# A change to a kernel

A Trainium2 kernel in raw Bass. Each change is traced through the code before it is run; then its result is given, and at the end why.

## The inputs

From the reference program:

~~~python
kernel_name = 'mk_seq_preln_d2_jaxref_r8_bd11f4'
~~~

The reference program's inputs, by name, type and shape:

~~~text
L0_attn_x: float32 [4, 256, 256]
L0_attn_Wqkv: float32 [256, 384]
L0_attn_bqkv: float32 [384]
L0_attn_Wout: float32 [256, 256]
L0_attn_bout: float32 [256]
L0_ffn_gate_w: float32 [32, 256]
L0_ffn_Wg: float32 [32, 256, 96]
L0_ffn_Wu: float32 [32, 256, 96]
L0_ffn_Wd: float32 [32, 96, 256]
L0_ffn_cWg: float32 [16, 256, 128]
L0_ffn_cWu: float32 [16, 256, 128]
L0_ffn_cWd: float32 [16, 128, 256]
L1_attn_w_in: float32 [256, 256]
L1_attn_b_in: float32 [256]
L1_attn_fm_in_w: float32 [1024, 256]
L1_attn_fm_conv_w: float32 [512, 4]
L1_attn_fm_conv_b: float32 [512]
L1_attn_fm_xproj_w: float32 [160, 512]
L1_attn_fm_dt_w: float32 [512, 128]
L1_attn_fm_dt_b: float32 [512]
L1_attn_fm_A_log: float32 [512, 16]
L1_attn_fm_D: float32 [512]
L1_attn_fm_out_w: float32 [256, 512]
L1_attn_bm_in_w: float32 [1024, 256]
L1_attn_bm_conv_w: float32 [512, 4]
L1_attn_bm_conv_b: float32 [512]
L1_attn_bm_xproj_w: float32 [160, 512]
L1_attn_bm_dt_w: float32 [512, 128]
L1_attn_bm_dt_b: float32 [512]
L1_attn_bm_A_log: float32 [512, 16]
L1_attn_bm_D: float32 [512]
L1_attn_bm_out_w: float32 [256, 512]
L1_attn_ln_g: float32 [256]
L1_attn_ln_b: float32 [256]
L1_attn_w_out: float32 [256, 256]
L1_attn_b_out: float32 [256]
L1_ffn_lut: float32 [16]
L1_ffn_gate_idx: int32 [688, 256]
L1_ffn_up_idx: int32 [688, 256]
L1_ffn_down_idx: int32 [256, 688]
~~~

## The kernel

This version passes the check below. Parts that the changes do not touch are left out, as marked.

~~~python
from contextlib import ExitStack
import numpy as np
import concourse.bass as bass
from concourse import mybir
ALU = mybir.AluOpType
ACT = mybir.ActivationFunctionType
AX = mybir.AxisListType
F32 = mybir.dt.float32
F32R = mybir.dt.float32r
U32 = mybir.dt.uint32
I32 = mybir.dt.int32
P = 128
# ... lines 13 to 25 left out
NEXP, TOPK, INTER = 32, 4, 96
# ... lines 27 to 34 left out
DI, DS, DCONV, DTR = 512, 16, 4, 128
DB = DI // P
# ... lines 37 to 82 left out
def constants(c, g):
    nc = c.nc
    s_set, s_const = c.sem("s_set"), c.sem("s_const")
    with nc.Block() as block:
        @block.gpsimd
        def _(e):
            e.memset(g.ident[:, :], 0.0).then_inc(s_set, 1)
# ... lines 90 to 92 left out
            e.affine_select(out=g.ident[:, :], in_=g.ident[:, :], compare_op=ALU.not_equal, fill=1.0,
                            base=0, pattern=[[-1, P]], channel_multiplier=1).then_inc(s_const, 1)
            e.wait_ge(s_const, 2)
def layernorm(c, g, name, src, feat, loads=None, beside=None, xn=None, table=None):
    nc = c.nc
    sem = lambda n: c.sem(f"{name}_{n}")
    s_stat, s_aggr, s_var, s_sd, s_r, s_xn, s_tp, s_ev = map(sem, "stat aggr var sd r xn tp ev".split())
    with ExitStack() as ctx:
# ... lines 101 to 106 left out
        with nc.Block() as block:
            @block.sync
            def _(e):
# ... lines 110 to 112 left out
            def _(e):
# ... lines 114 to 121 left out
                e.tensor_scalar(var, mv[:, :, 1], EPS, None, ALU.add).then_inc(s_var, 1)
# ... lines 123 to 129 left out
                e.tensor_scalar(q, q, -0.5, 1.5, ALU.mult, ALU.add).then_inc(s_r, 1)
# ... lines 131 to 139 left out
            def _(e):
# ... lines 141 to 147 left out
            def _(e):
                for k in range(KC):
                    for n in range(NB):
                        e.wait_ge(s_xn, n + 1)
                        e.transpose(ps[:, k, n * P:(n + 1) * P], xn[:, n, k * P:(k + 1) * P],
                                    g.ident[:, :]).then_inc(s_tp, 1)
def attention(c, g, wt, beside):
# ... lines 155 to 161 left out
    s_mx, s_pe, s_ri, s_x = c.counters("at_", "mx pe ri x", nc.vector)
# ... lines 163 to 166 left out
    with ExitStack() as ctx:
# ... lines 168 to 175 left out
        only = c.sb(ctx, "only", [P, 2])
# ... lines 177 to 197 left out
        bank = [t % 4 if t < FIRST + 8 else 1 for t in range(len(pieces))]
# ... lines 199 to 221 left out
        with nc.Block() as block:
            @block.sync
            def _(e):
                beside()
            @block.gpsimd
            def _(e):
# ... lines 228 to 231 left out
                for part in range(2):
                    for again in range(2):
                        to = selk[:, part, :, :].rearrange("p r (a s d) -> p r a s d", a=2, s=4)
                        e.tensor_copy(to[:, :, :, 2 * part + again, :], g.ident[0:KV, 0:KV].rearrange(
                            "p (r a d) -> p r a d", a=2, d=HD)).then_inc(s_se, 1)
                for part in range(2):
                    for again in range(2):
                        to = selq[:, part, :, :].rearrange("p r (a s d) -> p r a s d", a=2, s=4)
                        e.tensor_copy(to[:, :, :, 2 * again + part, :], g.ident[:, :].rearrange(
                            "p (r a d) -> p r a d", a=2, d=HD)).then_inc(s_se, 1)
                e.wait_ge(wt.at_in, wt.at_n)
                e.tensor_tensor(g.x[:, :, :], g.x[:, :, :],
                                wt.bout[:, :].unsqueeze(1).broadcast_to([P, NB, D]), ALU.add).then_inc(s_xb, 1)
# ... lines 245 to 276 left out
            def _(e):
# ... lines 278 to 285 left out
                def pack(t):
# ... lines 287 to 289 left out
                    if what == "v":
                        e.wait_ge(s_v, 1)
                        for n in range(NB):
                            mm = e.transpose(at[:, n * KV:(n + 1) * KV], vT[KV:P, n * P:(n + 1) * P],
                                             g.ident[KV:P, KV:P])
                    elif what == "k":
                        _, p, h = pieces[t]
                        e.matmul(at, selk[:, 0, p, :], kh[:, half(h)], start=True, stop=False)
                        mm = e.matmul(at, selk[:, 1, p, :], kl[:, half(h)], start=False, stop=True)
                    else:
                        _, p, h, j = pieces[t]
# ... lines 301 to 323 left out
                def turn(n, u, s):
# ... lines 325 to 328 left out
                    for kb in range(QB):
                        for gg in range(GROUPS):
                            mm = e.transpose(tps[:, kb, gg, :], prob[:, u % NP, gg, kb * P:(kb + 1) * P],
                                             g.ident[:, :])
# ... lines 333 to 376 left out
            def _(e):
                def unpack(t):
# ... lines 379 to 382 left out
                    if what == "k":
                        _, p, h = pieces[t]
# ... lines 385 to 387 left out
                    else:
                        _, p, h, j = pieces[t]
# ... lines 390 to 394 left out
                e.scalar_tensor_tensor(kl[:, :], kps, wt.bkv[0:KV, 0:1], kh[:, :].bitcast(F32), ALU.add,
                                       ALU.subtract).then_inc(s_kl, 1)
                for i in range(KC):
                    e.wait_ge(s_qh, i + 1)
                    e.scalar_tensor_tensor(ql[:, i, :], qps[i], wt.bq[:, i:i + 1], qh[:, i, :].bitcast(F32), ALU.add,
# ... lines 400 to 403 left out
                def maximum(n, u, s):
                    e.wait_ge(s_sc, START + n + 1)
                    e.tensor_reduce(mx[:, u, :], sps[:, u % 2, :, :], AX.X, ALU.max, negate=True).then_inc(s_mx, 1)
# ... lines 407 to 414 left out
                def residual(q, qb):
                    e.wait_ge(s_op, START + q + 1)
                    xs = g.x[:, bass.ds(q, 1), :].rearrange("p a d -> p (a d)")
                    e.tensor_tensor(xs, mps[:, 0:D], xs, ALU.add).then_inc(s_x, 1)
# ... lines 419 to 433 left out
            def _(e):
                def unpack(t):
# ... lines 436 to 439 left out
                    if what == "k":
                        _, p, h = pieces[t]
# ... lines 442 to 446 left out
                    else:
                        _, p, h, j = pieces[t]
# ... lines 449 to 465 left out
                def exps(n, u, s):
                    e.wait_ge(s_mx, START + n + 1)
# ... lines 468 to 489 left out
def experts(c, g, dram, wt, ctx):
# ... lines 491 to 499 left out
    s_g, s_u, s_d = c.counters("ex_", "g u d", nc.tensor)
# ... lines 501 to 538 left out
    with nc.Block() as block:
        @block.sync
        def _(e):
# ... lines 542 to 571 left out
        def _(e):
# ... lines 573 to 610 left out
        def _(e):
# ... lines 612 to 614 left out
            e.tensor_scalar(var, mv[:, :, 1], EPS, None, ALU.add).then_inc(s_var, 1)
# ... lines 616 to 624 left out
            e.tensor_scalar(q, q, -0.5, 1.5, ALU.mult, ALU.add).then_inc(s_r, 1)
# ... lines 626 to 653 left out
            e.tensor_reduce(rsm[:, 0, :], me[:, :, :], AX.X, ALU.add).then_inc(s_sm, 1)
# ... lines 655 to 660 left out
            pair = cw[:, :, 0:NEXP].rearrange("p n (c a) -> p n c a", a=2)
            e.tensor_tensor(cw[:, :, NEXP:NCW], pair[:, :, :, 0], pair[:, :, :, 1], ALU.add).then_inc(s_pr, 1)
# ... lines 663 to 667 left out
            e.scalar_tensor_tensor(wt.b_out[:, :], wps[:, 1, :], float(D), wt.b_out[:, :], ALU.mult,
                                   ALU.add).then_inc(s_wo, 1)
# ... lines 670 to 674 left out
            def blocks(j):
                for k in range(K):
# ... lines 677 to 683 left out
                    e.wait_ge(s_u, START + n + 1)
# ... lines 685 to 698 left out
            for n in range(NB):
                e.wait_ge(s_yt, n // 2 + 1)
                yb = gps if n < NB // 2 else ups
                e.tensor_tensor(g.x[:, n, :], yb[:, (n % 4) * D:(n % 4 + 1) * D], g.x[:, n, :],
                                ALU.add).then_inc(s_yx, 1)
        @block.gpsimd
        def _(e):
# ... lines 706 to 712 left out
            with e.Fori(0, MOE_IT) as j:
                for k in range(K):
                    n, s = j * K + k, ESLOT[k]
                    for q in range(2):
# ... lines 717 to 719 left out
                        e.tensor_tensor(part, part, lt[:, q, :], ALU.add).then_inc(s_la, 1)
        @block.tensor
        def _(e):
# ... lines 723 to 730 left out
            def down(slot, wslot):
                for q in range(KC):
                    o = 2 * KC * P + q * P
                    for w, x in ((wh, ah), (wl, ah), (wh, al)):
                        for h in range(NH):
                            mm = e.matmul(yps[:, q, half(h)], w[:, wslot, o:o + P], x[:, slot, half(h)],
                                          start=False, stop=False, skip_group_check=True)
                mm.then_inc(s_d, 1)
            for k in range(KC):
                for n in range(NB):
                    e.wait_ge(s_xn, n + 1)
                    e.transpose(yps[:, k, n * P:(n + 1) * P], xn[:, n, k * P:(k + 1) * P],
                                g.ident[:, :]).then_inc(s_tp, 1)
# ... lines 744 to 755 left out
            for n in range(NB):
                mm = e.transpose(lps[:, n, :], lT[:, n * P:(n + 1) * P], g.ident[0:NEXP, 0:NEXP])
# ... lines 758 to 770 left out
            for n in range(NB):
                mm = e.transpose(ctps[:, n * P:(n + 1) * P], cw[:, n, :], g.ident[:, :])
                if n % (NB // NH) == NB // NH - 1:
                    mm.then_inc(s_ct, 1)
            rows(ups, 0, 1, s_u)
# ... lines 776 to 778 left out
            for q in range(KC):
                for h in range(NH):
                    mm = e.matmul(yps[:, q, half(h)], wh[:, ZW, 0:P], ah[:, ZA, half(h)], start=True, stop=False,
                                  skip_group_check=True)
            mm.then_inc(s_d, 2)
            def blocks(j):
                for k in range(K):
# ... lines 786 to 792 left out
                    if more:
                        rows(ups, after, 1, s_u)
# ... lines 795 to 798 left out
            e.wait_ge(s_ye, 1)
            e.wait_ge(s_yv, 1)
            for n in range(NB):
                yb = gps if n < NB // 2 else ups
                for q in range(KC):
                    o = (n % 4) * D + q * P
                    mm = e.transpose(yb[:, o:o + P], yT[:, q, n * P:(n + 1) * P], g.ident[:, :])
                if n % 2:
                    mm.then_inc(s_yt, 1)
NSEG = 4
NHS = HALF // SEQ
PSTEP = 2 * DS
SSTEP = 2 * PSTEP
STEPS = NSEG * SSTEP
# ... lines 813 to 818 stand in the diff
LPARTS = [slice(i * LUTW // 8, (i + 1) * LUTW // 8) for i in range(8)]
WPARTS = [slice(i * D, (i + 1) * D) for i in range(2 * DI // D)]
def in_turn(*programs):
    dues = [[next(p, NEVER), i, p] for i, p in enumerate(programs)]
    while (first := min(dues))[0] < NEVER:
        yield first[0]
        first[0] = next(first[2], NEVER)
class Side:
    def __init__(self, program):
        self.program, self.due = program, -1
    def advance(self, step):
        while self.due <= step:
            self.due = next(self.program, NEVER)
    def finish(self):
        self.advance(NEVER - 1)
def on_pool(n):
    return n % PSTEP % 7 in (1, 3, 5) and n % PSTEP < PSTEP - LATE
def pool_steps(n):
    full, part = divmod(n, PSTEP)
    return full * sum(on_pool(i) for i in range(PSTEP)) + sum(on_pool(i) for i in range(part))
def vector_steps(n):
    return n - pool_steps(n)
def place(n):
    pair = n // PSTEP
    return n // SSTEP, pair, 2 * (pair % 2) + n % 2, n % 2, n // 2
def summed(pair):
    order = []
    for n in range(pair * PSTEP, (pair + 1) * PSTEP):
        if not on_pool(n):
            order.append(n)
        if n - LATE >= pair * PSTEP and on_pool(n - LATE):
            order.append(n - LATE)
    return order
def mamba_weights(c, dram, dr, w):
    chunks = lambda n: dram[f"{dr}_{n}"].rearrange("(k p) n -> p k n", p=P)
# ... lines 854 to 867 left out
def mamba(c, g, dram, wt, ws, acc, hh, hl, sc):
# ... lines 869 to 876 left out
    s_xb, s_bcc, s_bc, s_xl, s_lr, s_dm, s_ab, s_e1, s_ln, s_mx, s_dt, s_dtc, s_u = map(
        sem, "xb bcc bc xl lr dm ab e1 ln mx dt dtc u".split())
    s_rb, s_rc = ([sem(f"row_{n}{i}") for i in range(w)] for n, w in (("b", BROWS), ("c", CROWS)))
    s_da, s_ub, s_sc, s_hv, s_hp, s_av, s_ap, s_sk, s_g, s_om, s_oa = map(
        sem, "da ub sc hv hp av ap sk g om oa".split())
    xi, sz, dt, u, raw, e1 = sc.xi, sc.sz, sc.dt, sc.u, sc.raw, sc.e1
    RB, RC, uB, hS, hV, hP = sc.RB, sc.RC, sc.uB, sc.hS, sc.hV, sc.hP
    with ExitStack() as ctx:
        ya = [c.ps(ctx, f"ya{i}", [P, HALF]) for i in range(2)]
        da = [c.ps(ctx, f"da{i}", [P, HALF]) for i in range(DABUF)]
        S0, S1, S2 = (c.ps(ctx, f"side{i}", [P, HALF]) for i in range(3))
        DTB = [S1, S0, S2, S2]
        LB = [S2, S0]
        OB = [S0, S2]
        XB = [S0, S1]
# ... lines 892 to 897 stand in the diff
                if i == 3:
                    yield
                mm = e.matmul(to[:, :], wp[:, q, m * P:(m + 1) * P], x[:, q, half_of(k)], start=i == 0,
                              stop=i == len(terms) - 1)
            mm.then_inc(done, 1)
        def x_tensor(e, k, m):
            if m:
                e.wait_ge(s_raw, DB * k + m)
            else:
                e.wait_ge(s_u, DB * (k - 1) + 2)
                e.wait_ge(s_dtc, DB * (k - 1) + 2)
                e.wait_ge(s_zc, DB * k)
            yield from in_rows(e, k, m, S0, s_x)
        def conv_tensor(e, k, m):
            if m == 0:
                e.wait_ge(s_dg, DB * PADC * (k // 2 + 1))
            e.wait_ge(s_nt, DB * (k - 1) + m + 1)
            for t in range(PADC):
                if t:
                    yield
                o = t if k < 2 else 2 * PADC - t
                mm = e.matmul(S1[:, :], sc.dg[:, m, t, :], raw[:, m % 2, :, o:o + SEQ], start=False, stop=t == PADC - 1,
                              skip_group_check=True)
            mm.then_inc(s_c, 1)
# ... lines 922 to 937 stand in the diff
                    e.wait_ge(s_raw, 2 * DB) if m == 0 else None
                    e.wait_ge(s_u, DB) if m == 1 else None
                    e.wait_ge(s_dtc, DB) if m == 1 else None
                    e.wait_ge(s_zc, DB * k + m - 1) if m >= 2 else None
                elif m == 0:
                    e.wait_ge(s_oa, KC * (k - 1))
                elif m < 3:
                    e.wait_ge(s_u, DB * k + m)
                    e.wait_ge(s_dtc, DB * k + m)
                else:
                    e.wait_ge(s_zc, DB * k + 1)
                for _ in in_rows(e, k, DB + m, GZ[k][m], s_z):
                    yield dues[m] + 1
                if m < DB - 1:
                    yield dues[m + 1]
        def rows_tensor(e, k, t0):
            e.wait_ge(sc.xp_in, 32 * (k // 2 + 1))
            e.wait_ge(s_xi, DB + k)
            e.wait_ge(s_cv, DB * k)
            for q in range(DB):
                mm = e.matmul(S1[0:2 * DS, :], sc.xp[:, q, DTR:DTR + 2 * DS], xi[:, k % 2, q, :], start=q == 0,
                              stop=q == DB - 1)
                if q == DB - 1:
                    mm.then_inc(s_xb, 1)
                yield t0 + q + 1
            e.wait_ge(s_raw, DB * (k + 1))
            if k == 1:
                e.wait_ge(s_zc, 2 * DB - 1)
            else:
                e.wait_ge(s_oa, KC * (k - 2) + 1)
            for q in range(DB):
                mm = e.matmul(S0[:, :], sc.xp[:, q, 0:DTR], xi[:, k % 2, q, :], start=q == 0, stop=q == DB - 1)
                if q == DB - 1:
                    mm.then_inc(s_xl, 1)
                yield t0 + DB + q + 1
        def dt_tensor(e, k, d):
            if d == 0:
                e.wait_ge(s_lr, k + 1)
                e.wait_ge(s_bcc, k + 1)
            elif d == 2:
                if k == 1:
                    e.wait_ge(s_wl, 2 * len(WPARTS))
                if k:
                    e.wait_ge(s_zc, DB * (k + 1))
            elif d == 3:
# ... lines 983 to 988 stand in the diff
                e.wait_ge(s_g, DB * (k + 1))
                e.wait_ge(s_raw, DB * min(k + 3, NSEG))
                e.wait_ge(s_zc, DB * (k + 2))
            else:
                e.wait_ge(s_u, DB * (k + 2))
                e.wait_ge(s_dtc, DB * (k + 2))
            for q in range(DB):
                mm = e.matmul(OB[m][:, :], w.out[:, q, m * P:(m + 1) * P], sz[:, k % 2, q, :], start=q == 0,
                              stop=q == DB - 1)
                if q == DB - 1:
                    mm.then_inc(s_om, 1)
                yield t0 + q + 1
        def last_out_tensor(e):
            k = NSEG - 1
# ... lines 1003 to 1006 left out
            for m in range(KC):
                for q in range(2):
                    e.matmul(LB[m][:, :], w.out[:, q, m * P:(m + 1) * P], sz[:, k % 2, q, :], start=q == 0, stop=False,
                             skip_group_check=True)
                    yield 49 + 2 * m + q
            yield NEVER - 1
            for q in range(2, DB):
                e.wait_ge(s_g, DB * k + q + 1)
                for m in range(KC):
                    mm = e.matmul(LB[m][:, :], w.out[:, q, m * P:(m + 1) * P], sz[:, k % 2, q, :], start=False,
                                  stop=q == DB - 1, skip_group_check=True)
                    if q == DB - 1:
                        mm.then_inc(s_om, 1)
        def side_tensor(e, seg):
            k = seg + 1
            if seg:
# ... lines 1023 to 1053 stand in the diff
            e.wait_ge(s_wl, len(WPARTS) + i)
            e.activation(S2[:, :].rearrange("p (k n) -> p k n", k=KC), sc.win[:, :, p], ACT.Copy).then_inc(s_wp, 1)
            e.activation(sc.wh[:, :, p], sc.win[:, :, p], ACT.Copy).then_inc(s_wh, 1)
        def copy_x(e, k, m):
            e.wait_ge(s_x, DB * k + m + 1)
            if m >= 2:
                e.wait_ge(s_c, DB * (k - 1) + m - 1)
            elif k == 1:
                e.wait_ge(s_cs, (DCONV - 1) * DB)
            e.activation(raw[:, m % 2, :, PADC:PADC + SEQ], by_seq(S0[:, :]), ACT.Copy).then_inc(s_raw, 1)
        def copy_conv(e, k, m):
            e.wait_ge(s_c, DB * (k - 1) + m + 1)
            if m == 0 and k > 1:
                e.wait_ge(s_sk, DB * (k - 1))
            e.activation(xi[:, k % 2, m, :], S1[:, :], ACT.Copy).then_inc(s_cv, 1)
# ... lines 1069 to 1079 left out
            e.activation(sz[:, k % 2, m, :], GZ[k][m][:, :], ACT.Copy).then_inc(s_zc, 1)
        def diagonals(e, m):
            e.wait_ge(s_c, DB)
            for t in range(PADC):
                e.activation(sc.dg[:, m, t, :], g.ident[:, :], ACT.Identity,
                             scale=ws[1].cvw[:, m, t:t + 1]).then_inc(s_dg, 1)
        def silu_x(e, k):
            e.wait_ge(s_cv, DB * k)
            e.activation(xi[:, k % 2, :, :], xi[:, k % 2, :, :], ACT.Silu).then_inc(s_xi, 1)
        def silu_z(e, k):
            e.wait_ge(s_zc, DB * (k + 1))
            e.activation(sz[:, k % 2, :, :], sz[:, k % 2, :, :], ACT.Silu).then_inc(s_sz, 1)
        def copy_rows(e, k):
            e.wait_ge(s_xb, k + 1)
# ... lines 1094 to 1099 stand in the diff
            e.wait_ge(s_xl, k + 1)
            if k:
                e.wait_ge(s_dm, DB * k)
            e.activation(sc.dtr[:, :], S0[:, :], ACT.Copy).then_inc(s_lr, 1)
        def parts(e, k, d):
            e.wait_ge(s_dm, DB * k + d + 1)
            if d == 1:
                e.wait_ge(s_bc, 16 * (k + 1))
            e.activation(e1[:, d % 2, :], DTB[d][:, :], ACT.Abs, bias=ws[k // 2].dtb[:, d:d + 1]).then_inc(s_ab, 1)
            e.activation(u[:, d, :], DTB[d][:, :], ACT.Relu, bias=ws[k // 2].dtb[:, d:d + 1]).then_inc(s_mx, 1)
        def exp(e, k, d):
            e.wait_ge(s_ab, DB * k + d + 1)
            e.activation(e1[:, d % 2, :], e1[:, d % 2, :], ACT.Exp, scale=-1.0).then_inc(s_e1, 1)
        def log(e, k, d):
            e.wait_ge(s_mx, DB * k + d + 1)
# ... lines 1115 to 1127 stand in the diff
                exp(e, 0, d)
            for step in (log, keep_dt):
                for d in range(2):
                    step(e, 0, d)
        def project_scalar(e, k):
            yield 10
            copy_x(e, k, 0)
            newest_tap(e, k, 0)
            yield 13
            copy_x(e, k, 1)
            yield 16
            copy_conv(e, k, 0)
            newest_tap(e, k, 1)
            yield 18
            copy_x(e, k, 2)
            yield 21
            copy_conv(e, k, 1)
            newest_tap(e, k, 2)
            yield 22
            parts(e, k - 1, 3)
            yield 23
            copy_x(e, k, 3)
            yield 24
            exp(e, k - 1, 3)
            yield 25
            log(e, k - 1, 3)
            yield 26
# ... lines 1155 to 1164 stand in the diff
            parts(e, 0, 2)
            yield 4
            exp(e, 0, 2)
            yield 5
            log(e, 0, 2)
# ... lines 1170 to 1217 stand in the diff
                yield 1
                copy_z(e, seg, 2)
                yield 2
                copy_z(e, seg, 3)
            yield 4
            silu_z(e, seg)
            e.preload_act_table_set("natural_log_exp_and_others")
            yield 8
            parts(e, seg, 2)
            yield 9
            exp(e, seg, 2)
            yield 11
            log(e, seg, 2)
            yield 15
            keep_dt(e, seg, 2)
        def middle_scalar(e, seg):
# ... lines 1234 to 1264 stand in the diff
            yield 21
            parts(e, NSEG - 1, 3)
            yield 22
            exp(e, NSEG - 1, 3)
            yield 23
            log(e, NSEG - 1, 3)
            yield 27
            keep_dt(e, NSEG - 1, 3)
            yield from table_scalar(e)
        def table_scalar(e):
            for i, p in enumerate(LPARTS):
                yield 34 + 2 * i
                e.activation(sc.lh[:, p], g.lutw[:, p], ACT.Copy).then_inc(s_lh, 1)
        def side_scalar(e, seg):
            return first_scalar(e) if seg == 0 else middle_scalar(e, seg) if seg < NSEG - 1 else last_scalar(e)
        def split_vector(e, i):
            p = WPARTS[i]
            e.wait_ge(s_wp, i + 1)
            e.wait_ge(s_wh, len(WPARTS) + i + 1)
            e.tensor_tensor(sc.wl[:, :, p], S2[:, :].rearrange("p (k n) -> p k n", k=KC), sc.wh[:, :, p].bitcast(F32),
                            ALU.subtract).then_inc(s_wl, 1)
        def table_vector(e, i):
            e.wait_ge(s_lh, i + 1)
            p = LPARTS[i]
            e.tensor_tensor(sc.ll[:, p], g.lutw[:, p], sc.lh[:, p].bitcast(F32), ALU.subtract).then_inc(s_ll, 1)
        def out_vector(e, k, m):
# ... lines 1291 to 1333 stand in the diff
            table_vector(e, 0)
        with nc.Block() as block:
            @block.sync
            def _(e):
                mamba_weights(c, dram, "bm", ws[1])
                rows = STEPS // 2
                row = lambda r, at: dram["bc"][at + r % DS:at + r % DS + 1, half_of(r // (SSTEP // 2))].broadcast_to([P, HALF])
                for i in range(rows + BEHIND):
                    if i < rows:
                        if i % (SSTEP // 2) == 0:
                            e.wait_ge(s_bc, 16 * (i // (SSTEP // 2) + 1))
                        if i >= BROWS:
                            e.wait_ge(s_ub, i - BROWS + 1)
                        e.dma_start(RB[:, i % BROWS, :], row(i, 0)).then_inc(s_rb[i % BROWS], 16)
# ... lines 1348 to 1354 left out
            def _(e):
# ... lines 1356 to 1360 left out
                for w in ws:
                    e.wait_ge(w.ready, w.count)
                    for d in range(DB):
                        e.tensor_scalar(w.dD[:, d, :], g.ident[:, :], w.Dv[:, d:d + 1], None,
                                        ALU.mult).then_inc(s_dd, 1)
                e.tensor_tensor(g.x[:, :, :], g.x[:, :, :], wt.b_out[:, :].unsqueeze(1).broadcast_to([P, NB, D]),
                                ALU.add).then_inc(s_res, 1)
                for r in range((STEPS + LATE) // 2):
                    if 2 * r < STEPS:
                        seg, pair, d = place(2 * r)[:3]
                        if r % DS == 0:
                            e.wait_ge(s_u, DB * seg + d + 2)
# ... lines 1373 to 1388 left out
            def _(e):
# ... lines 1390 to 1432 left out
                side = None
                for n in range(STEPS):
                    seg, pair, d, b, r = place(n)
                    if n % SSTEP == 0:
                        if side:
                            side.finish()
                        side = Side(side_scalar(e, seg))
                        e.wait_ge(s_A, 4)
                    if n % PSTEP < 2:
# ... lines 1442 to 1452 left out
                    side.advance(n % SSTEP)
                side.finish()
            @block.vector
            def _(e):
# ... lines 1457 to 1464 left out
                def gate(pair, b):
                    last, seg, d = (pair + 1) * PSTEP, pair // 2, 2 * (pair % 2) + b
# ... lines 1467 to 1479 left out
                        e.wait_ge(s_hh, KC * h + m + 1)
                        hs = half_of(h)
                        e.tensor_tensor(hl[:, m, hs], acc[:, m, hs], hh[:, m, hs].bitcast(F32),
                                        ALU.subtract).then_inc(s_hl, 1)
                e.wait_ge(ws[0].ready, ws[0].count)
                for m in range(DB):
                    e.wait_ge(s_raw, m + 1)
                    e.wait_ge(s_tap, m + 1)
                    to = by_seq(xi[:, 0, m, :])
                    for t in range(PADC):
                        e.wait_ge(s_cs, PADC * m + t)
                        e.scalar_tensor_tensor(to, raw[:, m % 2, :, t:t + SEQ], ws[0].cvw[:, m, t:t + 1], to, ALU.mult,
                                               ALU.add).then_inc(s_cs, 1)
                for m in range(DB):
# ... lines 1494 to 1501 stand in the diff
                    if n % SSTEP == 0:
                        if side:
                            side.finish()
                        side = Side(side_vector(e, seg))
                    if pair and n % PSTEP in (GATE_AT, GATE_AT + 1):
                        gate(pair - 1, n % PSTEP - GATE_AT)
                    e.wait_ge(s_da, 2 * n + 2)
                    e.wait_ge(s_ub, r + 1)
                    way = slice(None) if seg < 2 else slice(None, None, -1)
                    a = da[n % DABUF]
                    if on_pool(n):
                        k = pool_steps(n)
                        if k >= HBUF:
                            e.wait_ge(s_hp, k - HBUF + 1)
                        e.tensor_tensor_scan(hS[:, k % HBUF, way], a[:, way], uB[:, r % UPAIRS, b, way], 0.0,
                                             ALU.mult, ALU.add).then_inc(s_sc, 1)
                    else:
                        e.tensor_tensor_scan(a[:, way], a[:, way], uB[:, r % UPAIRS, b, way], 0.0,
                                             ALU.mult, ALU.add).then_inc(s_sc, 1)
                    if n and not on_pool(n - 1):
                        product(n - 1)
                    side.advance(n % SSTEP)
                side.finish()
# ... lines 1525 to 1527 left out
                gate(STEPS // PSTEP - 1, 0)
                gate(STEPS // PSTEP - 1, 1)
                for i in range(4, len(LPARTS)):
                    table_vector(e, i)
                for m in range(KC):
                    out_vector(e, NSEG - 1, m)
            @block.tensor
            def _(e):
                def add(n, at, done):
                    return e.matmul(ya[n % 2][:, :], g.ident[:, :], at, start=False, stop=False,
                                    skip_group_check=True).then_inc(done, 1)
# ... lines 1539 to 1544 left out
                def whole(program):
                    for _ in program:
# ... lines 1547 to 1558 left out
                        e.wait_ge(s_tap, m - 1)
                    else:
                        e.wait_ge(s_h, m + 1)
                    whole(in_rows(e, 0, m, XB[m % 2], s_x))
                whole(in_rows(e, 0, DB, GZ[0][0], s_z))
                whole(in_rows(e, 0, DB + 1, GZ[0][1], s_z))
                e.wait_ge(sc.xp_in, 32)
                e.wait_ge(s_tap, DB)
                rows(0)
                rows(1)
                whole(in_rows(e, 0, DB + 2, GZ[0][2], s_z))
                whole(in_rows(e, 0, DB + 3, GZ[0][3], s_z))
                rows(2)
                rows(3)
# ... lines 1573 to 1578 stand in the diff
                        side = Side(side_tensor(e, seg))
                    e.wait_ge(s_dd, DB * (seg // 2 + 1))
                    begun = 0
                    for i, n in enumerate(summed(pair)):
                        if n % 2 == begun and begun < 2:
                            d = 2 * (pair % 2) + begun
                            if pair:
                                e.wait_ge(s_g, 2 * pair - 1 + begun)
                            e.matmul(ya[begun][:, :], ws[seg // 2].dD[:, d, :], xi[:, seg % 2, d, :], start=True,
                                     stop=False, skip_group_check=True).then_inc(s_sk, 1)
                            begun += 1
                        if on_pool(n):
                            k = pool_steps(n)
                            e.wait_ge(s_hp, k + 1)
                            add(n, hP[:, k % PBUF, :], s_ap)
                        else:
# ... lines 1595 to 1601 stand in the diff
    nc = c.nc
    sem = lambda n: c.sem("fo_" + n)
    s_t, s_z, s_bs, s_ag, s_va, s_ln, s_r, s_nw, s_x, s_xn, s_tp, s_hi, s_lo = map(
        sem, "t z bs ag va ln r nw x xn tp hi lo".split())
    s_g, s_u, s_si, s_a, s_ah, s_al, s_y, s_xo, s_o = map(sem, "g u si a ah al y xo o".split())
    M, HB = len(FB), NB // NH
    tables = [(h, m) for h in range(NH) for m in range(M)]
    def views(w):
        bounds = np.cumsum([0, KC * FM, KC * FM, KC * BW, M * D])
        return [w[:, a:b].rearrange("p (k n) -> p k n", k=n) for a, b, n in zip(bounds, bounds[1:], (KC, KC, KC, M))]
    with ExitStack() as ctx:
        (gh, uh, bh, dh), (gl, ul, bl, dl) = views(lh), views(ll)
        xh, xl = (c.sb(ctx, n, [P, KC, T], F32R) for n in ("ff_xh", "ff_xl"))
        xn = c.sb(ctx, "ff_xn", [P, NB, D])
# ... lines 1616 to 1627 left out
        with nc.Block() as block:
            @block.tensor
            def _(e):
                def turn(h):
                    for k in range(KC):
                        for n in range(HB):
                            e.wait_ge(s_xn, h * HB + n + 1)
                            mm = e.transpose(turned[h][:, k, n * P:(n + 1) * P], xn[:, h * HB + n, k * P:(k + 1) * P],
                                             g.ident[:, :])
                        mm.then_inc(s_tp, 1)
                def gates(i):
# ... lines 1639 to 1651 left out
                    for j, (wh, wl, sem) in enumerate(((gh, gl, s_g), (uh, ul, s_u))):
# ... lines 1653 to 1673 left out
                for h in range(NH):
                    for n in range(HB):
                        at = slice((h * HB + n) * P, (h * HB + n + 1) * P)
                        for k in range(KC):
                            mm = e.transpose(pt[h][:, n, k * P:(k + 1) * P], acc[:, k, at], g.ident[:, :])
# ... lines 1679 to 1694 left out
            def _(e):
                def variance(l, h, count, done):
# ... lines 1697 to 1700 left out
                    e.tensor_scalar(va[:, l, blocks(h)], mv[:, l, blocks(h), 1], EPS, None, ALU.add).then_inc(s_va, 1)
                def inverse(l, h, count):
# ... lines 1703 to 1708 left out
                    e.tensor_scalar(q, q, -0.5, 1.5, ALU.mult, ALU.add).then_inc(s_nw, 1)
# ... lines 1710 to 1716 left out
                def output(h):
                    e.wait_ge(s_z, h + 1)
                    for n in range(HB):
                        b = h * HB + n
                        e.scalar_tensor_tensor(g.x[:, b, :], pz[h][:, n, :], ri[:, 0, b:b + 1], g.x[:, b, :],
                                               ALU.mult, ALU.add).then_inc(s_x, 1)
# ... lines 1723 to 1733 left out
                def act(i):
# ... lines 1735 to 1741 left out
                    else:
                        e.wait_ge(s_u, i + 1 - h)
# ... lines 1744 to 1751 left out
                def result(h):
                    for n in range(HB):
                        b = h * HB + n
                        e.wait_ge(s_y, b // 2 + 1)
                        e.tensor_tensor(g.x[:, b, :], down[h][:, n, :], g.x[:, b, :], ALU.add).then_inc(s_xo, 1)
# ... lines 1757 to 1784 left out
            def _(e):
                def inverse(l, h, count):
                    v, r = va[:, l, blocks(h)], ri[:, l, blocks(h)]
                    e.wait_ge(s_va, count)
                    e.activation(r, v, ACT.Ln).then_inc(s_ln, 1)
                    e.wait_ge(s_ln, count)
# ... lines 1791 to 1824 left out
            def _(e):
# ... lines 1826 to 1831 left out
def build(nc, dram, out):
    with ExitStack() as ctx:
# ... lines 1834 to 1838 left out
        g.ident = c.sb(ctx, "ident", [P, P])
        g.iota_l = c.sb(ctx, "iota_l", [P, LUT])
        g.lutb = c.sb(ctx, "lutb", [P, LUT])
        dram["cw"] = nc.dram_tensor("cw_rows", (NCW, T), F32, kind="Internal").ap()
# ... lines 1843 to 1928 left out
def kernel(**inputs):
    import numpy as np
    import concourse.bacc as bacc
    from concourse.bass_utils import run_bass_kernel_spmd
# ... lines 1933 to 1964 left out
    for dr in ("fm", "bm"):
        n = f"L1_attn_{dr}_"
# ... lines 1967 to 1980 left out
~~~

## The check

Each version is built for the chip and then run in the instruction-level simulator with its race detector on. The run must end, and the outputs must be finite and agree with the reference within bounds. A version can fail by a data race, a semaphore race, a deadlock, NaN or inf, wrong values, a read of memory that it has not written, or a refusal by the build. The simulator fills memory that was never written with NaN and refuses most reads of bytes that still belong to an earlier tile.

## Change 1, to the kernel above

~~~diff
--- before.py
+++ after.py
@@ -813,6 +813,7 @@
 BROWS, CROWS = 3, 5
 UPAIRS, CBUF, PBUF, DABUF, HBUF = 3, 4, 3, 3, 4
 LATE = 4
+AHEAD = 2
 GATE_AT = 2
 BEHIND = 2
 NEVER = 10 ** 6
@@ -892,6 +893,10 @@
         INB = [[S0, S1], [S2, da[0]]]
         half_of = lambda seg: slice(seg % 2 * HALF, (seg % 2 + 1) * HALF)
         GZ = [[ya[0], ya[1], da[1], da[2]], [S0, S2, S0, S2], [S2, S1, S0, S2], [S2, S1, S0, S2]]
+        def due_from(due, program):
+            for _ in program:
+                due += 1
+                yield due
         def in_rows(e, k, m, to, done):
             terms = [(wp, x, q) for q in range(KC) for wp, x in ((sc.wh, hh), (sc.wh, hl), (sc.wl, hh))]
             for i, (wp, x, q) in enumerate(terms):
@@ -922,16 +927,31 @@
         def project_tensor(e, k):
             e.wait_ge(s_wl, len(WPARTS) * (k // 2 + 1))
             e.wait_ge(s_hl, KC * min(k + 1, NH))
-            for due, work in ((3, x_tensor(e, k, 0)), (6, x_tensor(e, k, 1)), (8, conv_tensor(e, k, 0)),
-                              (11, x_tensor(e, k, 2)), (13, conv_tensor(e, k, 1)), (15, None), (16, x_tensor(e, k, 3)),
-                              (18, conv_tensor(e, k, 2)), (22, conv_tensor(e, k, 3))):
-                yield due
-                if work:
-                    for _ in work:
-                        due += 1
-                        yield due
-                else:
-                    dt_tensor(e, k - 1, 3)
+            yield 3
+            yield from due_from(3, x_tensor(e, k, 0))
+            if k == 1:
+                yield 5
+                sum_tensor(e, 0, 2)
+            yield 6
+            yield from due_from(6, x_tensor(e, k, 1))
+            yield 8
+            yield from due_from(8, conv_tensor(e, k, 0))
+            if k > 1:
+                yield 10
+                sum_tensor(e, k - 1, 2)
+            yield 11
+            yield from due_from(11, x_tensor(e, k, 2))
+            yield 13
+            yield from due_from(13, conv_tensor(e, k, 1))
+            yield 15
+            dt_tensor(e, k - 1, 3)
+            yield 16
+            yield from due_from(16, x_tensor(e, k, 3))
+            yield 18
+            yield from due_from(18, conv_tensor(e, k, 2))
+            yield 22
+            yield from due_from(22, conv_tensor(e, k, 3))
+            sum_tensor(e, k - 1, 3)
         def gate_tensor(e, k, dues):
             for m in range(DB):
                 if k == 1:
@@ -983,6 +1003,11 @@
                 e.wait_ge(s_u, DB * k + 3)
                 e.wait_ge(s_dtc, DB * k + 3)
             e.matmul(DTB[d][:, :], sc.dtw[:, d * P:(d + 1) * P], sc.dtr[:, :], start=True, stop=True).then_inc(s_dm, 1)
+        def sum_tensor(e, k, d):
+            e.wait_ge(s_mx, DB * k + d + 1)
+            e.wait_ge(s_ln, DB * k + d + 1)
+            e.matmul(DTB[d][:, :], g.ident[:, :], u[:, d, :], start=False, stop=True,
+                     skip_group_check=True).then_inc(s_dt, 1)
         def out_tensor(e, k, m, t0):
             w = ws[k // 2]
             if m == 0:
@@ -1023,31 +1048,44 @@
                 yield 2
                 dt_tensor(e, seg, 2)
             if k == NSEG:
+                yield 10
+                sum_tensor(e, seg, 2)
                 yield 15
                 dt_tensor(e, seg, 3)
-                yield 22
-                yield from out_tensor(e, seg - 1, 0, 22)
+                yield 20
+                yield from out_tensor(e, seg - 1, 0, 20)
+                yield 24
+                sum_tensor(e, seg, 3)
                 yield 28
                 yield from out_tensor(e, seg - 1, 1, 28)
                 yield from last_out_tensor(e)
                 return
             yield from project_tensor(e, k)
-            yield 25
+            yield 26
             if k == 1:
-                yield from gate_tensor(e, k, [25, 27, 29, 31])
+                yield from gate_tensor(e, k, [26, 28, 30, 32])
             else:
-                yield from out_tensor(e, seg - 1, 0, 25)
-            yield 33
-            yield from rows_tensor(e, k, 33)
-            yield 43
+                yield from out_tensor(e, seg - 1, 0, 26)
+            yield 35
+            yield from rows_tensor(e, k, 35)
+            yield 45
             dt_tensor(e, k, 0)
-            yield 44
+            yield 46
             dt_tensor(e, k, 1)
-            if k > 1:
-                yield 45
-                yield from out_tensor(e, seg - 1, 1, 45)
-                yield 51
-                yield from gate_tensor(e, k, [51, 53, 57, 59])
+            if k == 1:
+                yield 52
+                sum_tensor(e, k, 0)
+                yield 53
+                sum_tensor(e, k, 1)
+                return
+            yield 47
+            yield from out_tensor(e, seg - 1, 1, 47)
+            yield 52
+            sum_tensor(e, k, 0)
+            yield 53
+            sum_tensor(e, k, 1)
+            yield 54
+            yield from gate_tensor(e, k, [54, 56, 58, 60])
         def split_scalar(e, i):
             p = WPARTS[i]
             e.wait_ge(sc.win_in, 32)
@@ -1094,6 +1132,7 @@
             if k:
                 e.wait_ge(s_ln, DB * k)
             e.activation(sc.bcr[:, :], S1[0:2 * DS, :], ACT.Copy).then_inc(s_bcc, 1)
+        def send_rows(e, k):
             e.wait_ge(s_bcc, k + 1)
             e.dma_start(dram["bc"][:, half_of(k)], sc.bcr[:, :]).then_inc(s_bc, 16)
         def copy_low_rank(e, k):
@@ -1115,13 +1154,14 @@
             e.wait_ge(s_e1, DB * k + d + 1)
             e.activation(DTB[d][:, :], e1[:, d % 2, :], ACT.Ln, bias=1.0).then_inc(s_ln, 1)
         def keep_dt(e, k, d):
-            e.wait_ge(s_u, DB * k + d + 1)
+            e.wait_ge(s_dt, DB * k + d + 1)
             e.activation(dt[:, d, :], DTB[d][:, :], ACT.Copy).then_inc(s_dtc, 1)
         def silu_input(e, k):
             silu_x(e, k)
             e.preload_act_table_set("natural_log_exp_and_others")
         def first_dt_scalar(e):
             copy_rows(e, 0)
+            send_rows(e, 0)
             copy_low_rank(e, 0)
             for d in range(2):
                 parts(e, 0, d)
@@ -1155,10 +1195,10 @@
             copy_conv(e, k, 2)
             newest_tap(e, k, 3)
             yield 29
+            copy_conv(e, k, 3)
+            yield 30
             keep_dt(e, k - 1, 3)
-            yield 30
-            copy_conv(e, k, 3)
-            yield 31
+            yield 33
             silu_input(e, k)
         def first_scalar(e):
             yield 3
@@ -1170,48 +1210,50 @@
             yield 9
             keep_dt(e, 0, 2)
             yield from project_scalar(e, 1)
-            yield 33
+            yield 35
             copy_z(e, 1, 0)
-            yield 34
+            yield 36
             copy_z(e, 1, 1)
-            yield 35
+            yield 37
             diagonals(e, 0)
-            yield 36
+            yield 38
             copy_z(e, 1, 2)
-            yield 37
+            yield 39
             diagonals(e, 1)
-            yield 38
+            yield 40
             copy_z(e, 1, 3)
             in_weights(e, dram, "bm", sc)
-            yield 39
+            yield 41
             diagonals(e, 2)
-            yield 40
+            yield 42
             diagonals(e, 3)
-            yield 42
+            yield 44
             copy_rows(e, 1)
-            yield 46
+            yield 45
+            send_rows(e, 1)
+            yield 48
             copy_low_rank(e, 1)
-            yield 47
+            yield 49
             split_scalar(e, 0)
-            yield 49
+            yield 51
             parts(e, 1, 0)
-            yield 50
+            yield 52
             exp(e, 1, 0)
             parts(e, 1, 1)
-            yield 51
+            yield 53
             exp(e, 1, 1)
             split_scalar(e, 1)
-            yield 52
+            yield 54
             log(e, 1, 0)
-            yield 53
+            yield 55
             log(e, 1, 1)
-            yield 55
+            yield 57
             split_scalar(e, 2)
-            yield 56
+            yield 58
             keep_dt(e, 1, 0)
-            yield 57
+            yield 59
             keep_dt(e, 1, 1)
-            yield 59
+            yield 61
             split_scalar(e, 3)
         def begin_scalar(e, seg):
             if seg > 1:
@@ -1234,31 +1276,33 @@
             k = seg + 1
             yield from in_turn(begin_scalar(e, seg), project_scalar(e, k))
             if k == 2:
-                yield 33
+                yield 35
                 e.wait_ge(s_dm, 2 * DB)
                 dt_weights(e, dram, "bm", sc)
-            yield 42
+            yield 44
             copy_rows(e, k)
-            yield 46
+            yield 45
+            send_rows(e, k)
+            yield 48
             copy_low_rank(e, k)
-            yield 49
+            yield 51
             parts(e, k, 0)
-            yield 50
+            yield 52
             exp(e, k, 0)
             parts(e, k, 1)
-            yield 51
+            yield 53
             exp(e, k, 1)
-            yield 52
+            yield 54
             log(e, k, 0)
-            yield 53
+            yield 55
             log(e, k, 1)
-            yield 56
+            yield 58
             keep_dt(e, k, 0)
-            yield 57
+            yield 59
             keep_dt(e, k, 1)
-            yield 58
+            yield 61
             copy_z(e, k, 0)
-            yield 60
+            yield 62
             copy_z(e, k, 1)
         def last_scalar(e):
             yield from begin_scalar(e, NSEG - 1)
@@ -1291,43 +1335,38 @@
             e.wait_ge(s_om, KC * k + m + 1)
             from_bank = LB[m] if k == NSEG - 1 else OB[m]
             e.tensor_tensor(acc[:, m, half_of(k)], from_bank[:, :], acc[:, m, half_of(k)], ALU.add).then_inc(s_oa, 1)
-        def softplus(e, k, d):
-            e.wait_ge(s_ln, DB * k + d + 1)
-            e.wait_ge(s_mx, DB * k + d + 1)
-            e.tensor_tensor(DTB[d][:, :], DTB[d][:, :], u[:, d, :], ALU.add).then_inc(s_dt, 1)
+        def input_vector(e, k, d):
             e.wait_ge(s_dt, DB * k + d + 1)
             e.tensor_tensor(u[:, d, :], DTB[d][:, :], xi[:, k % 2, d, :], ALU.mult).then_inc(s_u, 1)
         def side_vector(e, seg):
             k = seg + 1
-            yield 11 if seg else 5
-            softplus(e, seg, 2)
-            yield 25 if k < NSEG else 23
-            softplus(e, seg, 3)
+            yield 13 if seg else 8
+            input_vector(e, seg, 2)
+            yield 28
+            input_vector(e, seg, 3)
             if seg == 0:
-                yield 47
+                yield 49
                 split_vector(e, 0)
-                yield 51
+                yield 53
                 split_vector(e, 1)
-                yield 52
-                softplus(e, k, 0)
-                yield 53
-                softplus(e, k, 1)
-                yield 55
+                yield 56
+                input_vector(e, k, 0)
+                yield 57
+                input_vector(e, k, 1)
                 split_vector(e, 2)
-                yield 59
+                yield 61
                 split_vector(e, 3)
                 return
+            yield 33 if k < NSEG else 28
+            out_vector(e, seg - 1, 0)
             if k < NSEG:
-                yield 32
-                out_vector(e, seg - 1, 0)
-                yield 52
-                softplus(e, k, 0)
+                yield 54
                 out_vector(e, seg - 1, 1)
-                yield 53
-                softplus(e, k, 1)
+                yield 56
+                input_vector(e, k, 0)
+                yield 57
+                input_vector(e, k, 1)
                 return
-            yield 30
-            out_vector(e, seg - 1, 0)
             yield 36
             out_vector(e, seg - 1, 1)
             yield 56
@@ -1494,8 +1533,8 @@
                     for t in range(PADC):
                         e.tensor_scalar(sc.dg[:, m, t, :], g.ident[:, :], ws[0].cvw[:, m, t:t + 1], None,
                                         ALU.mult).then_inc(s_dg, 1)
-                softplus(e, 0, 0)
-                softplus(e, 0, 1)
+                input_vector(e, 0, 0)
+                input_vector(e, 0, 1)
                 side = None
                 for n in range(STEPS):
                     seg, pair, d, b, r = place(n)
@@ -1573,6 +1612,8 @@
                 e.wait_ge(s_h, KC * NH)
                 for d in range(DB - 1):
                     dt_tensor(e, 0, d)
+                for d in range(2):
+                    sum_tensor(e, 0, d)
                 for pair in range(STEPS // PSTEP):
                     seg = pair // 2
                     if pair % 2 == 0:
@@ -1595,7 +1636,7 @@
                             k = vector_steps(n)
                             e.wait_ge(s_hv, k + 1)
                             add(n, hV[:, k % CBUF, :], s_av)
-                        side.advance(pair % 2 * PSTEP + i)
+                        side.advance(pair % 2 * PSTEP + i + AHEAD)
                     if pair % 2:
                         side.finish()
 def finish(c, g, out, wt, acc, lh, ll):
~~~

### Trace

1. Hunks in order.
 - `AHEAD = 2` is a new constant. `due_from` numbers a program's pauses.
 - `project_tensor` is unrolled, with `sum_tensor` calls inserted.
 - `sum_tensor` is new: `g.ident` times `u[:, d, :]`, accumulated into `DTB[d]` (S1, S0, S2, S2), increments `s_dt`.
 - `side_tensor` and the ACT and DVE side programs get new due numbers.
 - `copy_rows` loses its DMA to `send_rows`.
 - `keep_dt` waits on `s_dt` instead of `s_u`.
 - `softplus` becomes `input_vector`, without the add into the bank.
 - Two sums run before the loop. PE advances its side to `i + AHEAD`.

2. Does the sum add, or overwrite? `dt_tensor` writes the full `DTB[d]` with `start=True`, which sets its written bits. `log` then replaces the data from ACT. The Trainium skill (PSUM) states that ACT writes leave the bits alone and that a matmul without the first flag adds where they are set. No other matmul enters the bank before the sum, so the result is Ln + Relu, the old value. `conv_tensor` uses the same form over an ACT-written S1. The operands are ident and `u` in SBUF with PSUM output, as in `add`; the declared dtype of `sc.u` is not printed.

3. Order around the sum. It waits `s_mx` and `s_ln` at DB*k+d+1, so `u` and the bank are written. `input_vector` overwrites `u[:, d, :]` only after `s_dt`, so PE has read it. DVE's lost `s_mx`/`s_ln` waits are carried through PE.

4. Counts of `s_dt`. PE issues (0,0),(0,1) before the loop. Segment 0 gives (0,2) at 5, (0,3) after conv 3, then (1,0) at 52 and (1,1) at 53. Segment 1 gives (1,2) at 10, (1,3), (2,0), (2,1). Segment 3 gives (3,2) and (3,3). The order is monotonic and PE is the only incrementer, 16 in all.

5. `keep_dt` no longer waits for DVE: who now protects the bank and `xi`?
 - S1 after (k-1,0): the next ACT write is `newest_tap`, after `copy_x(k,0)`. That needs `s_x`, and `x_tensor(k,0)` waited `s_u` and `s_dtc` at DB*(k-1)+2.
 - S0 after (k-1,1): the same wait covers it.
 - S2 after d=2: `dt_tensor(k-1,3)` waits both at DB*(k-1)+3.
 - S2 after d=3: gate m=1 for k=1 waits both at 4. Out m=1 waits both at DB*(seg+1).
 - Segment 3 out m=0 into S0, now at 20: gate m=2 of k=3 waited `s_u` 14 and `s_dtc` 14, and `s_zc` 16 covers that z copy.
 - `xi` overwritten by `copy_conv(k,m)`: `x_tensor(k,0)` carries `s_u` past (k-2,3), reached through `s_x`.
 - `u` overwritten by `parts(k,3)`: `dt_tensor(k,3)` waited `s_u` DB*k+3.
 All writes are ordered.

6. One pair is left: `keep_dt` (ACT) and `input_vector` (DVE) both start after `s_dt` and both read `DTB[d]`. The memory is never changed by either, so no value depends on their order. The Trainium skill does warn that two engines reading one bank and quadrant collide on silicon. Whether the simulator reports a read against a read is not shown by the printed lines. This remains open as a risk. The dues (8/9, 13/15, 28/30, 56/58) put the ACT read later, except 28/27 in segment 3, but order nothing.

7. Deadlock from AHEAD. An item due D runs on PE after list index D-2. ACT at step E needs roughly the scan and product of E-3 (DABUF 3; its wait lines are left out). A product needs the add four vector steps back (CBUF 4).
 - Segment 0, D=6 waits `copy_x(1,0)` at E=10. ACT 10 needs product 7, vector index 4, which needs the add of n=0. PE has done it.
 - D=22, conv 3 waits newest_tap at 26. Product 23 is vector index 13 and needs index 9, n=16. PE stands at index 20, beyond n=20. Satisfied.
 - D=30, gate m=2 waits `copy_z(1,0)` at 35. ACT 35 needs product 32, vector index 20, needing index 16 = n=28. In `summed`, n=28 is at index 26, and PE has passed 28. Product 32 is issued in DVE step 33, before the gate at 34 that needs every add of pair 0 but the last.
 - D=32, gate m=3 waits `copy_z(1,1)` at 36. ACT 36 needs n=33, a pool scan, issued at DVE step 33, still before the gate. Pool's `s_u` 4 comes from input (0,3) at 28, whose sum PE already issued at 24. This is the tightest place, and it holds.

8. Sums against ACT.
 - D=10 waits log at 11. D=15 waits keep at 15, which waits only that sum. Conv 1 at 13 waits newest_tap at 16, with no path back to PE beyond the sum.
 - The last sum follows conv 3, resumed at 24, and waits log at 25. ACT 29 takes conv 3 and ACT 30 takes the sum, the same order as PE.
 - D=52, 53 wait logs at 54, 55. DVE 56, 57 follow. Gate m=1 at 56 waits keep at 58, m=2 at 58 waits keep at 59, m=3 at 60 waits `copy_z` at 61. Each is within reach.
 - Segment 3: the sum at 24 waits log 23, input is at 28, and out m=1 at 28 waits keep 27.

9. Segment and pair boundaries. The first add of a pair waits `s_g`, given at DVE steps 2 and 3, and side items due up to 33 run before it. Rows at 35 need `silu_input` at 33, reachable. D=2 in a new segment waits `copy_z` at 2, and ACT 2 needs product 63, issued at DVE step 0. No cycle.

10. Rows. `send_rows` waits `s_bcc` and runs at 45, before `parts(k,1)` at 52 waits `s_bc`. For k=0 it follows directly. `dt_tensor(k,0)` at 45 waits low rank at 48, the same gap in due numbers as the old 43/46, with the 2 of AHEAD on top. The next `copy_rows` follows that `s_bc` wait on ACT.

11. Splits in segment 0: `split_scalar(1)` at 53 needs `split_vector(0)` at 49, number 2 at 57 needs 53, number 3 at 61 needs 57. DVE reaches `split_vector(2)` after inputs whose sums came at 52 and 53. S2 has no PE user then. No fault.

12. Weighing: counts, bits and buffer reuse close. The riskiest new access is the accumulation over ACT's data in `DTB[d]`, closed by the `s_ln` wait and the earlier `start=True`. The remaining doubt is the unordered double read of a bank (B), then a hidden wait that makes the tight places at D=30 and 32 hang (D). The forecast is a pass.

Verdict before the run: it passes the check (chance of passing: 72 in 100).

### Result

The version failed with a data race.

~~~text
PsumBankConflict: PSUM bank conflict (core 0): Activation READ(side1) and the earlier DVE READ(side1) both use PSUM bank 6, partitions 0-31, and nothing orders them: the earlier instruction is DVE instruction #533 and engine Activation is only synchronized with DVE instructions through #520.
Prior Instruction I-5443 : DVE TensorTensor wait:S[mb_dt]>=1 out=[dt.float32@u_set:[[2048, 128], [1, 512]]] in=[dt.float32@side1_set:[[512, 128], [1, 512]], dt.float32@xi_set:[[4096, 128], [1, 512]]] op=AluOpType.mult  update:S[mb_u]++1
Current Instruction I-4240 : ACT Activation wait:S[mb_dt]>=1 out=[dt.float32@dt_set:[[2048, 128], [1, 512]]] in=[dt.float32@side1_set:[[512, 128], [1, 512]], 0, 1, 0] func=ActivationFunctionType.Copy  update:S[mb_dtc]++1
~~~

## Trying a fix

Step 6 found this: ACT I-4240 in `keep_dt` and DVE #533 in `input_vector` both read side1, bank 6, after `mb_dt`>=1. Restoring `keep_dt`'s `s_u` wait supplies the order at every call. Segment 3's keep at 27 must then move behind its input at 28.

~~~diff
--- before.py
+++ after.py
@@ -1155,5 +1155,5 @@
             e.activation(DTB[d][:, :], e1[:, d % 2, :], ACT.Ln, bias=1.0).then_inc(s_ln, 1)
         def keep_dt(e, k, d):
-            e.wait_ge(s_dt, DB * k + d + 1)
+            e.wait_ge(s_u, DB * k + d + 1)
             e.activation(dt[:, d, :], DTB[d][:, :], ACT.Copy).then_inc(s_dtc, 1)
         def silu_input(e, k):
@@ -1313,5 +1313,5 @@
             yield 23
             log(e, NSEG - 1, 3)
-            yield 27
+            yield 30
             keep_dt(e, NSEG - 1, 3)
             yield from table_scalar(e)
~~~

`s_u` follows the DVE read and implies `s_dt`, so all 16 keeps are ordered and no count changes. The new risk is a cycle: keeps at 9, 15, 30, 58 and 59 follow inputs at 8, 13, 28, 56 and 57. In segment 3, PE at index 26 waits for ACT 30, which likely needs product 27 and so the add of n=20, already issued. A conflict hidden behind the first report remains possible. Chance of passing: 82 in 100.

The patched version passed the check.

The pass confirms that both edits together order the reads and let the run end; the patched version was not run on a chip. The patch cures the fault. It gives up the overlap of ACT's copy with DVE's multiply and the change's `s_dt` wait in `keep_dt`; the sums stay on PE. That the keep "must then move" from 27 was not tested alone and rests on left-out ACT lines.

## Why change 1 failed

The deciding rule is in the message and in the Trainium skill (PSUM): two engines on one bank and 32-partition quadrant must not overlap, reads against reads included. Before the change `keep_dt` waited `s_u`, which only DVE's multiply raises on completion, so DVE's read had ended. The change made `keep_dt` wait on `s_dt` instead, the count that also releases DVE's multiply, and nothing else ordered the two reads of side1.

On a chip. The harm comes if the reads overlap: the skill reports `PSUM_COLLISION`, status 1004 and mostly wrong read data. Overlap is likely, since one increment releases both.

The trace in hindsight. Step 6 went wrong. It found the exact pair, `keep_dt` and `input_vector` both after `s_dt`, and then argued that "no value depends on their order" because neither changes the bank. The Trainium skill (PSUM) says colliding reads mostly return wrong data, so that argument is false. The step left open whether the check reports a double read; the message shows that it does.

The step also noted that the due numbers mostly put ACT later, though it granted that they order nothing. The first pairs have none: `input_vector(e, 0, 0)` runs before DVE's loop, and `first_dt_scalar` calls `keep_dt` with no yield between.

Step 5 checked who writes the bank, `xi` or `u` next, which leaves reads beside reads to step 6. Step 12 then ranked the unordered double read as a doubt below a pass. The hang it feared at D=30 and 32 did not occur in the patched version, which keeps those PE lines and ran to its end in the simulator.

To carry over. When a wait on a PSUM reader is moved to the producer's semaphore, check whether another engine reads that bank and quadrant with no other wait between the two: reads by two engines need an order too, and step numbers in a schedule supply none.
